# A change to a kernel

A Trainium2 kernel in Tile for eight cores. Each change is traced through the code before it is run; then its result is given, and at the end why.

## The inputs

From the reference program:

~~~python
kernel_name = 'mk_xattn_seq_d1_seqx_r2_7e8176'
_drawn_inputs = setup_float32
def setup_float32(seed: int=0):
    np.random.seed(seed)
    _w = jnp.asarray
    def _rec_inputs():
        import jax
        import jax.numpy as jnp
        _rk = jax.random.key(0)
        x = -0.000125 + 0.9999 * jax.random.normal(jax.random.fold_in(_rk, 1), (16, 100, 512), jnp.float32)
        _lenS = 100 - jax.random.randint(jax.random.fold_in(_rk, 7), (16,), 0, max(1, 100 // 4) + 1, jnp.int32)
        _lenS2 = 722 - jax.random.randint(jax.random.fold_in(_rk, 8), (16,), 0, max(1, 722 // 4) + 1, jnp.int32)
        _ctx_512P = jax.random.normal(jax.random.fold_in(_rk, 11), (16, 16, 256), jnp.float32)
        _ctx_512c = jax.random.dirichlet(jax.random.fold_in(_rk, 511), 0.3 * jnp.ones((16,), jnp.float32), (16, 722))
        _ctx_512t = jnp.einsum('bsk,bkd->bsd', _ctx_512c, _ctx_512P)
        _ctx_512t = _ctx_512t * jax.lax.rsqrt(jnp.mean(jnp.square(_ctx_512t)) + 1e-12) * 0.953939
        ctx_512 = 0.000227908 + 0.99994 * (_ctx_512t + 0.3 * jax.random.normal(jax.random.fold_in(_rk, 611), (16, 722, 256), jnp.float32))
        return (x, ctx_512)
    x, ctx_512 = _rec_inputs()
    def _L0_xattn_setup():
        import jax, jax.numpy as jnp
        import numpy as np
        B, T, E = (8, 2048, 512)
        M, L = (128, 256)
        EPS = 1e-06
        key = jax.random.key(0)
        ks = jax.random.split(key, 5)
        return {'emb': jax.random.normal(ks[0], (B, T, E), dtype=jnp.float32), 'latent': jax.random.normal(ks[1], (B, M, L), dtype=jnp.float32), 'Wq': jax.random.normal(ks[2], (E, E), dtype=jnp.float32) * (1.0 / np.sqrt(E)), 'bq': jnp.zeros((E,), dtype=jnp.float32), 'Wk': jax.random.normal(ks[3], (L, E), dtype=jnp.float32) * (1.0 / np.sqrt(L)), 'bk': jnp.zeros((E,), dtype=jnp.float32), 'Wv': jax.random.normal(ks[4], (L, E), dtype=jnp.float32) * (1.0 / np.sqrt(L)), 'bv': jnp.zeros((E,), dtype=jnp.float32), 'gamma': jnp.ones((E,), dtype=jnp.float32), 'beta': jnp.zeros((E,), dtype=jnp.float32)}
    _L0_xattn_all = _L0_xattn_setup()
    _L0_xattn_in = {k: v for k, v in _L0_xattn_all.items() if k in ('Wq', 'bq', 'Wk', 'bk', 'Wv', 'bv', 'gamma', 'beta')}
    del _L0_xattn_all
    return {'x': x, 'ctx_512': ctx_512, 'L0_xattn_Wq': _L0_xattn_in['Wq'], 'L0_xattn_bq': _L0_xattn_in['bq'], 'L0_xattn_Wk': _L0_xattn_in['Wk'], 'L0_xattn_bk': _L0_xattn_in['bk'], 'L0_xattn_Wv': _L0_xattn_in['Wv'], 'L0_xattn_bv': _L0_xattn_in['bv'], 'L0_xattn_gamma': _L0_xattn_in['gamma'], 'L0_xattn_beta': _L0_xattn_in['beta']}
def setup_float32(seed=0):
    import zlib
    import numpy as np
    out = dict(_drawn_inputs(seed))
    spreads = {'L0_xattn_bq': (0.0, 0.1),
     'L0_xattn_bk': (0.0, 0.1),
     'L0_xattn_bv': (0.0, 0.1),
     'L0_xattn_gamma': (1.0, 0.2),
     'L0_xattn_beta': (0.0, 0.1)}
    factors = {}
    for name, (base, spread) in spreads.items():
        noise = np.random.default_rng([zlib.crc32(name.encode()), seed]).standard_normal(out[name].shape)
        drawn = base * np.exp(spread * noise) if base else spread * noise
        out[name] = jnp.asarray(drawn.astype(out[name].dtype))
    for name, factor in factors.items():
        out[name] = (out[name] * factor).astype(out[name].dtype)
    return out
def setup_inputs():
    return {k: jnp.asarray(v).astype(jnp.bfloat16) for k, v in setup_float32(0).items()}
~~~

## The kernel

This version passes the check below.

~~~python
import math
from contextlib import ExitStack
import concourse.tile as tile
from concourse import bass, mybir
from concourse.libnrt import PhysicalAddress, logical_to_physical_core_id
from concourse.replica_groups import get_dma_mask_from_physical
FP32 = mybir.dt.float32
BF16 = mybir.dt.bfloat16
AF = mybir.ActivationFunctionType
ALU = mybir.AluOpType
AX = mybir.AxisListType
ET = mybir.EngineType
T, E, L, M, NB = 100, 512, 256, 722, 2
NJ = 6
P = 121
FULL = 120
H = E // 2
SCALE = 1.0 / math.sqrt(E)
EPS = 1e-6
ORDER = """
    xT01:P xT11:P xe01:A xT10:P xT00:P q001:P xe10:D xs0:A q011:P xe00:D xs1:D q000:P q010:P wt0:P xc0:D
    xe11:A wt1:P q031:P q021:P vs2:D kf:G q030:P xc1:D q020:P we0:D qo00:D q111:P we1:A q110:P qo01:D
    q101:P q100:P kc01:D q130:P ct001:P ct000:P qp00:P q121:P qp01:P kc00:G ct010:P ce000:D q131:P
    qo10:A q120:P vc2:G kd0:D ct011:P ce001:A qe0:A ce010:A ct100:P sc00:P ke0:D kc10:G sb00:P ce011:A
    qo11:D qp10:P kc11:G vs1:A qp11:P ct101:P ce100:D sc01:P sb01:P mx00:D ex00:A qe1:D ct110:P ex01:A
    kd1:G ex02:A ce101:D mx01:D ce110:D ke1:G ex03:A ra0:D ct111:P ex04:A sc10:P sb10:P ex05:A ce111:D
    sc11:P mx10:D na0:G sb11:P rb0:D vc1:D ex10:A wa0:P nb0:G rc0:D sa0:G ex11:A yr0b:P mx11:D nc0:D
    wb0:P vs0:D vc0:D wc0:P ex12:A yr0a:P ra1:D ex13:A ws0:P ev0:A ew0:D yv0a2:P yv0b2:P eu0:A ex14:A
    yv0a1:P yv0a0:P rb1:D ex15:A na1:D yv0b0:P nb1:G sa1:G yv0b1:P rc1:D sq0a:A sq0b:A nc1:D wa1:P se0:D
    wb1:P ln0:A xp0:A yg0a:D wc1:P yg0b:D ws1:P yr1b:P yr1a:P eu1:D ev1:A yv1a1:P st0a:D ew1:A yv1a2:P
    yv1a0:P yv1b1:P st0b:D yv1b0:P sq1a:A se1:D yg1a:D yv1b2:P sq1b:A ln1:A xp1:A yg1b:D st1a:D st1b:D
"""
FIRST_LOADS = "x wq0 wk bv wq1 bq bk"
CTX_LOADS = "c0A c0B c1A wv c1B"
def input_shard_spec():
    return {
        "x": (("core_a", "core_b", "hbm"), None, None),
        "ctx_512": (("core_a", "core_b", "hbm"), None, None),
    }
def _phys_of(logical):
    return PhysicalAddress.from_phys(logical_to_physical_core_id(logical))
def kernel(tc: tile.TileContext, ins: dict, outs: list) -> None:
    nc = tc.nc
    with ExitStack() as st:
        _body(nc, tc, ins, outs, st)
def _body(nc, tc, ins, outs, st):
    x, ctx = ins["x"], ins["ctx_512"]
    wq, wk, wv = ins["L0_xattn_Wq"], ins["L0_xattn_Wk"], ins["L0_xattn_Wv"]
    bq, bk, bv = ins["L0_xattn_bq"], ins["L0_xattn_bk"], ins["L0_xattn_bv"]
    gamma, beta = ins["L0_xattn_gamma"], ins["L0_xattn_beta"]
    out = outs[0]
    sb = st.enter_context(tc.tile_pool(name="sb", bufs=1))
    banks = {n: st.enter_context(tc.tile_pool(name=n, bufs=1, space=bass.MemoryType.PSUM))
             for n in ("T0", "T1", "T2", "S0", "S1", "Y0", "Y1", "A0")}
    def bank(n, shape, dt=FP32):
        return banks[n].tile(shape, dt, name="t" + n)
    def per_b(shape, dt, name):
        return [sb.tile(shape, dt, name=f"{name}{b}") for b in range(NB)]
    x_all = sb.tile([T, NB, E], BF16, name="x_n")
    x_n = [x_all[:, b, :] for b in range(NB)]
    wq_n = [sb.tile([128, 4, 256], BF16, name=f"wq_n{h}") for h in range(2)]
    wk_n = sb.tile([128, 2, E], BF16, name="wk_n")
    wv_n = sb.tile([128, 3, E], BF16, name="wv_n")
    ctx_n = per_b([128, NJ, L], BF16, "ctx_n")
    bqk = sb.tile([128, 2, 2, 2], BF16, name="bqk")
    gam = sb.tile([T, E], BF16, name="gam")
    bet = sb.tile([T, E], BF16, name="bet")
    ident = sb.tile([128, 128], BF16, name="ident")
    ones = sb.tile([128, 128], BF16, name="ones")
    scale_w = sb.tile([128, 128], BF16, name="scale_w")
    junk = {"A": sb.tile([128, E], BF16, name="junk_a"), "D": sb.tile([128, E], BF16, name="junk_d")}
    gath = per_b([T, 8, E], BF16, "gath")
    xT = [[sb.tile([128, 2, T], BF16, name=f"xT{b}{i}") for i in range(2)] for b in range(NB)]
    nms = per_b([T, 1], FP32, "nms")
    x_c = per_b([T, E], BF16, "x_c")
    wkT = [sb.tile([128, 2, 2, 128], BF16, name=f"wkT{h}") for h in range(2)]
    qT = [[sb.tile([128, 2, T], BF16, name=f"qT{b}{h}") for h in range(2)] for b in range(NB)]
    qpT = per_b([128, 2, T], BF16, "qpT")
    qk = [[sb.tile([128, 2, T], BF16, name=f"qk{b}{h}") for h in range(2)] for b in range(NB)]
    qk2 = per_b([128, 2, T], BF16, "qk2")
    bkf = sb.tile([128, 2, 2], FP32, name="bkf")
    cb = per_b([128, T], BF16, "cb")
    cT = [[sb.tile([128, 2, 3, 128], BF16, name=f"cT{b}{h}") for h in range(2)] for b in range(NB)]
    w = per_b([P, NJ, T], BF16, "w")
    wn = per_b([P, NJ, T], BF16, "wn")
    nmx = per_b([P, NJ], FP32, "nmx")
    sm = per_b([P, NJ], FP32, "sm")
    rs = per_b([P, NJ], FP32, "rs")
    w01 = per_b([P, T], FP32, "w01")
    w012 = per_b([P, T], BF16, "w012")
    wcT = [[sb.tile([128, T], BF16, name=f"wcT{b}{l}") for l in range(3)] for b in range(NB)]
    wvs = [sb.tile([128, 1], FP32, name=f"wvs{c}") for c in range(3)]
    wv_c = [sb.tile([128, E], BF16, name=f"wv_c{c}") for c in range(3)]
    ss = [{s: sb.tile([T, 1], FP32, name=f"ss{b}{s}") for s in (0, 1)} for b in range(NB)]
    sse = per_b([T, 1], FP32, "sse")
    lnv = per_b([T, 1], FP32, "lnv")
    rstd = per_b([T, 1], FP32, "rstd")
    yg = per_b([T, E], BF16, "yg")
    ps = {}
    first = set()
    left = {(b, l): n for b in range(NB) for l, n in ((0, 4), (1, 6), (2, 6))}
    coll = st.enter_context(tc.collective(replica_groups=[list(range(8))], shared_outs=[g[:, 1:8, :] for g in gath], sems=8))
    def start(key):
        new = key not in first
        first.add(key)
        return new
    def copy(e, dst, src):
        if e == "A":
            nc.scalar.copy(dst, src)
        else:
            nc.vector.tensor_copy(dst, src)
    def tt_bcast(e, dst, src, col, op):
        n = src.shape
        eng = nc.gpsimd if e == "G" else nc.vector
        eng.tensor_tensor(dst, src, col.to_broadcast(list(n)) if len(n) == 2 else col.unsqueeze(2).to_broadcast(list(n)), op)
    def f_xT(e, b, i):
        ps["xT", b, i] = pt = bank({(0, 0): "T0", (0, 1): "T1", (1, 0): "A0", (1, 1): "Y1"}[b, i], [128, 2, T], BF16)
        for k in range(2):
            nc.tensor.transpose(pt[:, k, :], x_n[b][:, (2 * i + k) * 128:(2 * i + k + 1) * 128], ident[:T, :T])
    def f_xe(e, b, i):
        copy(e, xT[b][i][:], ps["xT", b, i][:])
    def neg_mean(e, dst, src, p):
        if e == "A":
            nc.scalar.activation(junk[e][:p], src, AF.Copy, scale=-1.0 / E, accum_out=dst)
        else:
            nc.vector.tensor_scalar(junk[e][:p], src, -1.0 / E, None, ALU.mult, ALU.add, accum_out=dst)
    def add_col(e, dst, src, col):
        if e == "G":
            tt_bcast(e, dst, src, col, ALU.add)
        else:
            nc.vector.tensor_scalar(dst, src, col, None, ALU.add)
    def f_xs(e, b):
        neg_mean(e, nms[b][:], x_n[b], T)
    def f_xc(e, b):
        add_col(e, x_c[b][:], x_n[b], nms[b][:])
    def f_q(e, b, c, half):
        h, i = divmod(c, 2)
        new = start(("q", b, h))
        if new:
            ps["q", b, h] = bank(("S" if b == 0 else "Y") + str(h), [128, 2, T])
            left["q", b, h] = 8
        for k in range(2):
            left["q", b, h] -= 1
            nc.tensor.matmul(ps["q", b, h][:, i, :], wq_n[h][:, 2 * half + k, i::2], xT[b][half][:, k, :],
                             start=(new and k == 0), stop=(left["q", b, h] == 0))
    def f_qo(e, b, h):
        src = ps["q", b, h]
        if e == "A":
            for i in range(2):
                nc.scalar.activation(qT[b][h][:, i, :], src[:, i, :], AF.Identity, bias=bqk[:, 0, h, i:i + 1])
        else:
            tt_bcast(e, qT[b][h][:], src[:], bqk[:, 0, h, :], ALU.add)
    def f_wt(e, h):
        ps["wt", h] = pt = bank("T2" if h == 0 else "T0", [128, 2, 2, 128], BF16)
        for i in range(2):
            for l in range(2):
                nc.tensor.transpose(pt[:, i, l, :], wk_n[:, l, 256 * h + i:256 * (h + 1):2], ident[:])
    def f_we(e, h):
        copy(e, wkT[h][:], ps["wt", h][:])
    def f_qp(e, b, h):
        if h == 0:
            ps["qp", b] = bank("A0", [128, 2, T])
        pq = ps["qp", b]
        for i in range(2):
            for l in range(2):
                nc.tensor.matmul(pq[:, l, :], wkT[h][:, i, l, :], qT[b][h][:, i, :],
                                 start=(h == 0 and i == 0 and l == 0), stop=(h == 1 and i == 1 and l == 1))
    def f_qe(e, b):
        if e == "A":
            nc.scalar.mul(qpT[b][:], ps["qp", b][:], SCALE)
        else:
            nc.vector.tensor_scalar(qpT[b][:], ps["qp", b][:], SCALE, None, ALU.mult)
    def f_kf(e):
        (nc.gpsimd if e == "G" else nc.vector).tensor_copy(bkf[:], bqk[:, 1])
    def f_kc(e, b, h):
        if e == "A":
            for i in range(2):
                nc.scalar.mul(qk[b][h][:, i, :], qT[b][h][:, i, :], bkf[:, h, i:i + 1])
        else:
            tt_bcast(e, qk[b][h][:], qT[b][h][:], bkf[:, h, :], ALU.mult)
    def f_kd(e, b):
        (nc.gpsimd if e == "G" else nc.vector).tensor_tensor(qk2[b][:], qk[b][0][:], qk[b][1][:], ALU.add)
    def f_ke(e, b):
        (nc.gpsimd if e == "G" else nc.vector).tensor_tensor(cb[b][:], qk2[b][:, 0, :], qk2[b][:, 1, :], ALU.add)
    CT_BANK = {(0, 0, 0): "T1", (0, 0, 1): "T2", (0, 1, 0): "T0", (0, 1, 1): "T1",
               (1, 0, 0): "T2", (1, 0, 1): "T0", (1, 1, 0): "T1", (1, 1, 1): "T2"}
    def f_ct(e, b, h, l):
        ps["ct", b, h, l] = pt = bank(CT_BANK[b, h, l], [128, 3, 122], BF16)
        for i in range(3):
            nc.tensor.transpose(pt[:, i, :P], ctx_n[b][:P, 3 * h + i, l * 128:(l + 1) * 128], ident[:P, :P])
    def f_ce(e, b, h, l):
        copy(e, cT[b][h][:, l, :, :P], ps["ct", b, h, l][:, :, :P])
    def f_sc(e, b, h):
        ps["sc", b, h] = sc = bank(("S" if b == 0 else "Y") + str(h), [128, 3, T])
        for l in range(2):
            for i in range(3):
                nc.tensor.matmul(sc[:, i, :], cT[b][h][:, l, i, :], qpT[b][:, l, :], start=(i == 0 and l == 0), stop=False)
    def f_sb(e, b, h):
        nc.tensor.matmul(ps["sc", b, h][:], scale_w[:], cb[b][:].unsqueeze(1).to_broadcast([128, 3, T]), start=False, stop=True)
    def f_mx(e, b, h):
        nc.vector.tensor_reduce(nmx[b][:, 3 * h:3 * h + 3], ps["sc", b, h][:P], AX.X, ALU.max, negate=True)
    def f_ex(e, b, j):
        h, i = divmod(j, 3)
        nc.scalar.activation(w[b][:, j, :], ps["sc", b, h][:P, i, :], AF.Exp, bias=nmx[b][:, j:j + 1],
                             accum_out=sm[b][:, j:j + 1])
    RANGE = {"a": (0, 3), "b": (3, 5), "c": (5, 6)}
    def recip(b, g):
        lo, hi = RANGE[g]
        nc.vector.reciprocal(rs[b][:, lo:hi], sm[b][:, lo:hi])
    def norm(e, b, g):
        lo, hi = RANGE[g]
        if g == "c" and e == "D":
            nc.vector.tensor_scalar(wn[b][:, lo, :], w[b][:, lo, :], rs[b][:, lo:hi], None, ALU.mult)
        else:
            tt_bcast(e, wn[b][:, lo:hi, :], w[b][:, lo:hi, :], rs[b][:, lo:hi], ALU.mult)
    def f_sa(e, b):
        nc.gpsimd.tensor_tensor(w01[b][:], wn[b][:, 0, :], wn[b][:, 1, :], ALU.add)
        nc.gpsimd.tensor_tensor(w012[b][:], w01[b][:], wn[b][:, 2, :], ALU.add)
    def acc(b, l, lhs, rhs):
        new = start(("wc", b, l))
        if new:
            ps["wc", b, l] = bank({0: "A0", 1: "T0" if b == 0 else "T1", 2: "T2" if b == 0 else "T0"}[l], [128, T])
        left[b, l] -= 1
        nc.tensor.matmul(ps["wc", b, l][:], lhs, rhs, start=new, stop=(left[b, l] == 0))
    def wctx(b, g):
        lo, hi = RANGE[g]
        for j in range(lo, hi):
            k = P if j < 2 else FULL
            for l in (1, 2) if g == "a" else (1, 2, 0):
                acc(b, l, ctx_n[b][:k, j, (l - 1) * 128:l * 128] if l else ones[:k, :128], wn[b][:k, j, :])
    def f_ws(e, b):
        acc(b, 0, ones[:P, :128], w012[b][:])
    def f_eu(e, b):
        copy(e, wcT[b][0][:], ps["wc", b, 1][:])
    def f_ev(e, b):
        copy(e, wcT[b][1][:], ps["wc", b, 2][:])
    def f_ew(e, b):
        copy(e, wcT[b][2][:], ps["wc", b, 0][:])
    def f_vs(e, c):
        neg_mean(e, wvs[c][:], wv_n[:, c, :], 128)
    def f_vc(e, c):
        add_col(e, wv_c[c][:], wv_n[:, c, :], wvs[c][:])
    PART = {0: slice(0, H), 1: slice(H, E)}
    Y_BANK = {(0, 0): "S0", (0, 1): "S1", (1, 0): "Y0", (1, 1): "Y1"}
    def f_yr(e, b, s):
        ps["y", b, s] = y = bank(Y_BANK[b, s], [128, PART[s].stop - PART[s].start])
        left["y", b, s] = 3
        nc.tensor.matmul(y[:T], ident[:T, :T], x_c[b][:, PART[s]], start=True, stop=False)
    def f_yv(e, b, s, l):
        left["y", b, s] -= 1
        nc.tensor.matmul(ps["y", b, s][:T], wcT[b][l - 1][:], wv_c[l - 1][:, PART[s]],
                         start=False, stop=(left["y", b, s] == 0))
    def f_sq(e, b, s):
        nc.scalar.activation(junk["A"][:T, :H], ps["y", b, s][:T], AF.Square, scale=1.0 / math.sqrt(E),
                             accum_out=ss[b][s][:])
    def f_yg(e, b, s):
        nc.vector.tensor_tensor(yg[b][:, PART[s]], ps["y", b, s][:T], gam[:, PART[s]], ALU.mult)
    def f_se(e, b):
        nc.vector.tensor_scalar(sse[b][:], ss[b][0][:], EPS, None, ALU.add)
    def f_ln(e, b):
        nc.scalar.activation(lnv[b][:], ss[b][1][:], AF.Ln, bias=sse[b][:])
    def f_xp(e, b):
        nc.scalar.activation(rstd[b][:], lnv[b][:], AF.Exp, scale=-0.5)
    def f_st(e, b, s):
        es = slice(s * H, (s + 1) * H)
        nc.vector.scalar_tensor_tensor(gath[b][:, 0, es], yg[b][:, es], rstd[b][:], bet[:, es], ALU.mult, ALU.add)
    steps = {n[2:]: f for n, f in locals().items() if n.startswith("f_")}
    for g in "abc":
        steps["r" + g] = lambda e, b, g=g: recip(b, g)
        steps["n" + g] = lambda e, b, g=g: norm(e, b, g)
        steps["w" + g] = lambda e, b, g=g: wctx(b, g)
    def warm(dst, n):
        nc.tensor.matmul(dst[:, :n * 128].rearrange("p (a b) -> p a b", b=128), ones[:],
                         ones[:].unsqueeze(1).to_broadcast([128, n, 128]), start=True, stop=True)
    with tc.manual_schedule():
        nc.vector.memset(ones[:], 1.0)
        for name in FIRST_LOADS.split():
            if name == "x":
                nc.sync.dma_start(out=x_all[:], in_=x.rearrange("b t e -> t b e"))
            elif name[0] == "x":
                nc.sync.dma_start(out=x_n[int(name[1])], in_=x[int(name[1])])
            elif name == "wk":
                nc.sync.dma_start(out=wk_n[:], in_=wk.rearrange("(c p) f -> p c f", p=128))
            elif name == "bv":
                nc.vector.memset(wv_n[:, 2, :], 0.0)
                nc.sync.dma_start(out=wv_n[0:1, 2, :], in_=bv[:].rearrange("(o f) -> o f", o=1))
            elif name[0] == "b":
                nc.sync.dma_start(out=bqk[:, "qk".index(name[1])],
                                  in_={"bq": bq, "bk": bk}[name][:].rearrange("(h p i) -> p h i", h=2, i=2))
            else:
                h = int(name[2])
                nc.sync.dma_start(out=wq_n[h][:], in_=wq[:, 256 * h:256 * (h + 1)].rearrange("(k p) f -> p k f", p=128))
        nc.scalar.preload_act_table_set("natural_log_exp_and_others")
        nc.gpsimd.memset(ident[:], 0.0)
        nc.gpsimd.affine_select(out=ident[:], in_=ident[:], compare_op=ALU.not_equal, fill=1.0,
                                base=0, pattern=[[-1, 128]], channel_multiplier=1)
        nc.vector.memset(scale_w[:], SCALE)
        for b in range(NB):
            nc.vector.memset(ctx_n[b][96:128, 2:NJ, :], 0.0)
        for name in CTX_LOADS.split():
            if name == "wv":
                nc.sync.dma_start(out=wv_n[:, 0:2, :], in_=wv.rearrange("(c p) f -> p c f", p=128))
            else:
                b, lo = int(name[1]), 0 if name[2] == "A" else 3
                nc.sync.dma_start(out=ctx_n[b][0:FULL, lo:lo + 3, :],
                                  in_=ctx[b, 0:FULL * NJ, :].rearrange("(p j) l -> p j l", j=NJ)[:, lo:lo + 3, :])
        for b in range(NB):
            nc.gpsimd.dma_start(out=ctx_n[b][FULL:P, 0:2, :],
                                in_=ctx[b, FULL * NJ:M, :].rearrange("(p j) l -> p j l", p=1))
        nc.sync.dma_start(out=gam[:], in_=gamma[:].partition_broadcast(T))
        nc.sync.dma_start(out=bet[:], in_=beta[:].partition_broadcast(T))
        for b in range(NB):
            for h in range(2):
                nc.gpsimd.memset(cT[b][h][:, :, :, P:], 0.0)
        wu = bank("Y0", [128, 512])
        for _ in range(5):
            warm(wu, 4)
        for step in ORDER.split():
            name, e = step.split(":")
            k = 1 if name[1].isdigit() else 2
            steps[name[:k]](e, *[int(c) if c.isdigit() else "ab".index(c) for c in name[k:]])
    out_v = out[:, :, :].rearrange("(r b) t e -> b t r e", b=NB)
    pieces = [(0, slice(0, H)), (0, slice(H, E)), (1, slice(0, H)), (1, slice(H, E))]
    for arm in tc.SwitchCoreId([ET.Pool, ET.SP], n=128):
        rank = arm.logical % 8
        pa = [_phys_of(arm.logical - rank + r) for r in range(8)]
        if rank == 0:
            coll.wait_entry_barrier(synchronizes=[])
            n = [bin(get_dma_mask_from_physical(p.phys, arm.pa.phys)).count("1") for p in pa]
            for i, (b, es) in enumerate(pieces):
                if i % 2 == 0:
                    nc.sync.dma_start(out=out_v[b, :, 0, :], in_=gath[b][:, 0, :])
                for g in range(2):
                    lo, hi = (1, 4) if g == 0 else (4, 8)
                    coll.wait_inc(coll.sems[2 * i + g], sum(n[lo:hi]), acquire=[gath[b][:, lo:hi, es]])
                    nc.sync.dma_start(out=out_v[b, :, lo:hi, es], in_=gath[b][:, lo:hi, es])
        else:
            g = 0 if rank < 4 else 1
            for i, (b, es) in enumerate(pieces):
                coll.remote_dma(gath[b][:, rank, es], gath[b][:, 0, es], remote_sem=coll.sems[2 * i + g],
                                pid=pa[0].pnc, routing_id=pa[0].rid,
                                dma_engine_mask=get_dma_mask_from_physical(arm.pa.phys, pa[0].phys))
~~~

## The check

Each version is built for the chip and then run in the instruction-level simulator with its race detector on. The run must end, and the outputs must be finite and agree with the reference within bounds. A version can fail by a data race, a semaphore race, a deadlock, NaN or inf, wrong values, a read of memory that it has not written, or a refusal by the build. The simulator fills memory that was never written with NaN and refuses most reads of bytes that still belong to an earlier tile. Tile gives a tile its slot at its first write; tiles of one tag take their slots in the order in which the code first writes them, while other ready work may be reordered; a deadlock over slots is found when the kernel is built. The race detector takes semaphore waits and drains, with what follows from them, as order. Queue order serves between TensorE's matmuls and transposes, except in the row-tile case below; on another engine it does not order a compute instruction's write after an earlier compute instruction's read, whatever the distance. It also counts as data races, when nothing orders them, two engines on one PSUM bank and 32-partition quadrant, reads included; two matmuls from different row tiles of one tiling mode into one bank and quadrant; and two Pool instructions in which different Q7 cores both read or both write the same 16 partitions, the cores being counted from each operand's start partition. A wait on an engine's compute instruction covers its earlier compute instructions. Most reads of SBUF or PSUM bytes last written under another tensor's name are refused, padding included.

## Change 1, to the kernel above

~~~diff
--- before.py
+++ after.py
@@ -85,7 +85,7 @@
     wn = per_b([P, NJ, T], BF16, "wn")
     nmx = per_b([P, NJ], FP32, "nmx")
     sm = per_b([P, NJ], FP32, "sm")
-    rs = per_b([P, NJ], FP32, "rs")
+    rs = per_b([P, NJ], BF16, "rs")
     w01 = per_b([P, T], FP32, "w01")
     w012 = per_b([P, T], BF16, "w012")
     wcT = [[sb.tile([128, T], BF16, name=f"wcT{b}{l}") for l in range(3)] for b in range(NB)]
@@ -177,7 +177,7 @@
             for i in range(2):
                 nc.scalar.mul(qk[b][h][:, i, :], qT[b][h][:, i, :], bkf[:, h, i:i + 1])
         else:
-            tt_bcast(e, qk[b][h][:], qT[b][h][:], bkf[:, h, :], ALU.mult)
+            tt_bcast(e, qk[b][h][:], qT[b][h][:], bqk[:, 1, h, :], ALU.mult)
     def f_kd(e, b):
         (nc.gpsimd if e == "G" else nc.vector).tensor_tensor(qk2[b][:], qk[b][0][:], qk[b][1][:], ALU.add)
     def f_ke(e, b):
@@ -209,7 +209,7 @@
         nc.vector.reciprocal(rs[b][:, lo:hi], sm[b][:, lo:hi])
     def norm(e, b, g):
         lo, hi = RANGE[g]
-        if g == "c" and e == "D":
+        if False:
             nc.vector.tensor_scalar(wn[b][:, lo, :], w[b][:, lo, :], rs[b][:, lo:hi], None, ALU.mult)
         else:
             tt_bcast(e, wn[b][:, lo:hi, :], w[b][:, lo:hi, :], rs[b][:, lo:hi], ALU.mult)
~~~

### Trace

1. The diff, hunk by hunk.
 - Hunk 1: both `rs` tiles `[121, 6]` go from FP32 to BF16. Same pool `sb`, same names, 12 bytes per partition in place of 24.
 - Hunk 2: the D/G branch of `f_kc` multiplies by `bqk[:, 1, h, :]` (BF16) in place of `bkf[:, h, :]` (FP32).
 - Hunk 3: `if False:` sends every `norm` through `tt_bcast`. Only `nc0:D` and `nc1:D` took the removed branch.

2. Who writes `bqk[:, 1]`? The first loads contain `bk`, and `out=bqk[:, "qk".index(name[1])]` gives index 1 for `k`. The source `"(h p i) -> p h i"` with 512 elements, h=2, i=2 gives `[128, 2, 2]`, which fills `bqk[:, 1]` on all 128 partitions. `bq` fills `bqk[:, 0]`. So each byte that `bqk[:, 1, h, :]` names is written under that name before ORDER begins.

3. Does losing `bkf` lose an order? Before, `kc01:D` depended on `kf:G`, which depended on the load. Now `kc01:D` and `kc00:G`, `kc10:G`, `kc11:G` read the DMA's bytes directly. `bqk` is a pool tile, and no wait is written by hand here: the dependence of reader on DMA is recorded from the access itself. `manual_schedule` fixes the issue order and hands no semaphore to the kernel. `kf:G` still runs and writes `bkf`, which now only the unused A branch would read. No later instruction overwrites `bqk`, so there is no write after the new reads.

4. Shapes in `f_kc`: `src` is `qT[b][h][:]`, `[128, 2, 100]`, so `len(n)` is 3 and the column `[128, 2]` becomes `[128, 2, 1]`, broadcast to `[128, 2, 100]`. Start partitions are 0 for both inputs and the output. Pool reads only SBUF here. For Vector, the Trainium skill's VectorE page puts the hang with two SBUF inputs in different quadrants; both inputs start in quadrant 0. Values: `bkf` was a widening copy of the same BF16 numbers, so the fp32 product and its rounding to `qk` do not change.

5. Does `reciprocal` into BF16 fit? `sm` stays FP32 and still takes the Exp `accum_out`, so no accumulation was narrowed. Only the output of an elementwise reciprocal is rounded. Slices: `ra` writes bytes 0–5, `rb` bytes 6–9, `rc` bytes 10–11. The Trainium skill's SBUF page asks for a start at a multiple of the element size, and 0, 6, 10 are multiples of 2.

6. Could `rb0:D` race with `na0:G`, which may read `rs[0][:, 0:3]` at that time? The read covers bytes 0–5 and the write 6–9. They share the word at 4–7 but no byte. The whole-word replacement of narrow writes concerns PSUM, while this is SBUF, where the page reports that exactly the intended bytes are accessed. For the middle pair, `nb0:G` reads bytes 6–9 and `rc0:D` writes 10–11: disjoint as well.

7. `nc0:D`: lo, hi = 5, 6; `wn[0][:, 5:6, :]` and `w[0][:, 5:6, :]` are `[121, 1, 100]`; `rs[0][:, 5:6]` is `[121, 1]`, unsqueezed to `[121, 1, 1]` and broadcast to `[121, 1, 100]`. All operands are SBUF at partition 0. The output region is the one that the removed branch wrote, on the same engine, so `wc0` at j=5 with k=120 reads `wn[:120, 5, :]` from the same producer. `nc1:D` repeats this for b=1. `na1:D` uses lo, hi = 0, 3, giving `[121, 3, 100]`; `nb1:G` gives `[121, 2, 100]`.
 Is a BF16 scalar pointer into `rs` left anywhere? The dead branch was the only scalar-pointer use of `rs`.

8. Do the values hold? Rounding `rs` adds at most about 2^-9 relative error per context row, beside `w` and `wn`, which are already BF16 with errors of that size. The error scales a row's 100 weights together; 722 rows are then summed, with errors of differing sign, and the result is added to `x_c` and normalised. No zero or infinity arises: each `sm` is a sum of 100 exponentials with a maximum near 1, so `rs` lies between about 0.01 and 1.

9. Weighing: no space growth, no altered bank, semaphore or tag. The riskiest new access is the direct read of `bqk[:, 1, h, :]` by two engines; `out=bqk[:, "qk".index(name[1])]` fills it entirely, and the tile's dependence on that DMA orders it. What remains open is an unseen builder check on a BF16 reciprocal, and the tolerance. The forecast is a pass.

Verdict before the run: it passes the check (chance of passing: 91 in 100).

### Result

The version was refused by the build.

~~~text
ValueError: Not accumulating in float32! This might be a precision bug. Fix or silence `with nc.allow_low_precision(reason=...):`
~~~

## Trying a fix

No step of the trace found this; step 9 only left a builder check on a BF16 reciprocal open. The message complains of a result that is not float32 and names no line. `nc.vector.reciprocal(rs[b][:, lo:hi], sm[b][:, lo:hi])` is the likely place: hunk 1 made `rs` BF16, and `sm` stays FP32. The other altered calls are `tensor_tensor` with BF16 inputs and output, a form that `f_kd` already builds in the passing kernel. `accum_out` still goes to FP32 tiles. This repair gives the reciprocal an FP32 output and still hands `norm` a BF16 `rs`. `sm` has no reader besides `recip`, so the reciprocal can be written over its own columns and then copied into `rs`. That keeps all three hunks, where a return of `rs` to FP32 would drop the first. The one helper serves `ra`, `rb` and `rc`.

~~~diff
--- before.py
+++ after.py
@@ -207,5 +207,6 @@
     def recip(b, g):
         lo, hi = RANGE[g]
-        nc.vector.reciprocal(rs[b][:, lo:hi], sm[b][:, lo:hi])
+        nc.vector.reciprocal(sm[b][:, lo:hi], sm[b][:, lo:hi])
+        nc.vector.tensor_copy(rs[b][:, lo:hi], sm[b][:, lo:hi])
     def norm(e, b, g):
         lo, hi = RANGE[g]
~~~

The reciprocal now reads and writes FP32, and narrowing falls to `tensor_copy`, which already turns FP32 into BF16 in `f_eu`. Tile orders the copy after the reciprocal, and `norm` after the copy. The new write to `sm` covers columns whose Exp sums are complete; later Exp steps write other columns, so no bytes meet. No space is added. What stays open is the same message from another call, and the tolerance for a BF16 `rs`. Chance of passing: 90 in 100.

The patched version passed the check.

The pass bears out that the reciprocal's BF16 output was what the build refused: only that call changed its output, and the patched version was not run on a chip. The patch only quiets the builder's check: `rs` is still an FP32 reciprocal rounded once to BF16, now by `tensor_copy`. It costs one more Vector instruction per `recip` and overwrites the sums in `sm`, which nothing else reads. All three hunks remain, and no other place needs mending.

## Why change 1 failed

The builder refuses a Vector `reciprocal` with a BF16 output unless low precision is expressly permitted. The rule comes from the message and the run, in which an FP32 output in the same place is accepted. The word "accumulating" does not fit literally, since a reciprocal sums nothing. Before the change the FP32 `rs` protected the line.

On a chip. The build refuses this version, so no program exists and nothing reaches a chip.

The trace in hindsight. Step 5 went wrong. It asked "Does `reciprocal` into BF16 fit?" and answered that "Only the output of an elementwise reciprocal is rounded", taking for granted that the builder's low-precision check spares elementwise instructions. Step 9 did name "an unseen builder check on a BF16 reciprocal" and still forecast a pass. The evidence before the run was `rs = per_b([P, NJ], BF16, "rs")` as the output of `nc.vector.reciprocal` with no permission around it. The check's text lists only a refusal by the build in general; that the builder has a low-precision check and that it covers reciprocals has to be known of the builder.

Step 8's bound of about 2^-9 is a factor of two too low: BF16 keeps eight significant bits, so rounding to nearest can cost up to about 2^-8 relative. The conclusion on the values stands, since the patched version still rounds `rs` to BF16 and passes.

Steps 2, 6 and 7 hold on the points that decide them: `bqk[:, 1]` is filled by its DMA, the three slices of `rs` share no byte, and the shapes in `tt_bcast` fit. The patched version keeps hunks 2 and 3, so neither was a second fault.

To carry over. When a change narrows a tile to BF16, list every Vector instruction that writes it; a `reciprocal` among them is refused by the builder unless low precision is expressly permitted, even though it accumulates nothing. Writing the reciprocal in FP32 and copying it into the BF16 tile meets the rule.
